# A change to a kernel

A Trainium2 kernel in raw Bass. Each change is traced through the code before it is run; then its result is given, and at the end why.

## The inputs

From the reference program:

~~~python
kernel_name = 'mk_audio_tower_d1_tok_audfeat512_r4_9cf363'
~~~

The reference program's inputs, by name, type and shape:

~~~text
x: float32 [64, 750, 2]
L0_tok_W: float32 [256, 128]
L0_tok_b: float32 [128]
L0_tok_gamma: float32 [128]
L0_tok_beta: float32 [128]
L0_attn_in_proj_w: float32 [384, 128]
L0_attn_in_proj_b: float32 [384]
L0_attn_out_proj_w: float32 [128, 128]
L0_attn_out_proj_b: float32 [128]
L0_attn_t: float32 [8]
L0_ffn_router_w: float32 [16, 128]
L0_ffn_gate_w: float32 [16, 128, 256]
L0_ffn_up_w: float32 [16, 128, 256]
L0_ffn_down_w: float32 [16, 256, 128]
~~~

## The kernel

This version passes the check below. Parts that the changes do not touch are left out, as marked.

~~~python
from contextlib import ExitStack
import numpy as np
import concourse.bass as bass
from concourse import mybir
F32 = mybir.dt.float32
U32 = mybir.dt.uint32
I32 = mybir.dt.int32
ALU = mybir.AluOpType
ACT = mybir.ActivationFunctionType
AX_X = mybir.AxisListType.X
P = 128
B = 64
S = 10
T = S // 2
D = 128
H = 8
DH = D // H
E = 16
F = 256
TOPK = 2
TOK = B * S
CHUNKS = S + 1
WROW = 2 * F + F
MAXB = TOK // P
NOV = (TOK * TOPK - E) // P
BLK = E + 1
ROWS = E * TOK
ROW = D + 3
TAIL = 4
NBUF = 4
FILL = 10
EPS_TOK = 1e-3
EPS_LN = 1e-5
FAR = -1e30
EARLY = 3
C_ID = 0
C_TRI = C_ID + P
C_ONE = C_TRI + P
C_HEAD = C_ONE + P
C_IOTA = C_HEAD + (2 * S - 1) * H
C_EBASE = C_IOTA + E
C_PAR = C_EBASE + E
C_DIST = C_PAR + P
C_THR = C_DIST + T * S
C_BLK = C_THR + MAXB - 1
C_DST = C_BLK + NOV
C_TOK = C_DST + TOPK * T
C_WQKV = C_TOK + T
C_WOUT = C_WQKV + 3 * D
C_WROUTE = C_WOUT + D
C_BQKV = C_WROUTE + E
C_END = C_BQKV + 3
# ... lines 53 to 70 left out
def audio_tower(nc, first, rows_d, gb, t_head, table, toks, expert_w, out):
    with ExitStack() as ctx:
        def sb(name, shape, dt=F32):
            return ctx.enter_context(nc.sbuf_tensor(name, shape, dt))
        def sem(name):
            return ctx.enter_context(nc.semaphore(name))
        ps = ctx.enter_context(nc.psum_tensor("ps", [P, 8, 512], F32))
# ... lines 78 to 82 left out
        zeros = sb("zeros", [P, P])
        gbo = sb("gbo", [P, 3, D])
        headT = sb("headT", [2, H])
        cst = sb("cst", [P, C_END])
# ... lines 87 to 101 left out
        bias = sb("bias", [2, T, S * H])
        prod = sb("prod", [P, T, S * P])
        sT = sb("sT", [S * H, T, P])
        mx = sb("mx", [P, 2, H])
        sc = sb("sc", [P, 2, S * H])
        ex = sb("ex", [P, 2, S * H])
        den = sb("den", [P, 2, H])
        rden = sb("rden", [P, 2, H])
        pn = sb("pn", [P, 2, S * H])
        v = sb("v", [P, S * D])
        prodv = sb("prodv", [P, T, S * D])
        oT = sb("oT", [P, T, P])
        h2 = sb("h2", [P, T, D])
        pay = sb("pay", [P, TOPK, T, ROW])
        x2T = sb("x2T", [P, T, P])
        top = sb("top", [P, T, 8])
        topi = sb("topi", [P, T, 8], U32)
        oh = sb("oh", [P, T, TOPK, E])
        mask = sb("mask", [P, T, E])
        cum = sb("cum", [P, T, E])
        chosen = sb("chosen", [1, E])
        ed = sb("ed", [P, T])
        ed1 = sb("ed1", [P, T])
        spick = sb("spick", [P, T, TOPK, E])
        slot = sb("slot", [P, T, TOPK], U32)
        ovm = sb("ovm", [1, E, MAXB - 1])
# ... lines 128 to 151 left out
        disp = nc.dram_tensor("disp", [ROWS, ROW], F32).ap()
        ybuf = nc.dram_tensor("ybuf", [TOPK * TOK, D], F32).ap()
# ... lines 154 to 159 left out
        zeros_set = sem("zeros_set")
# ... lines 161 to 167 left out
        h_ready = sem("h_ready")
        hb_ready = sem("hb_ready")
        xn_ready = sem("xn_ready")
# ... lines 171 to 177 left out
        v_ready = sem("v_ready")
# ... lines 179 to 183 left out
        scores_ps = sem("scores_ps")
        sub_ready = sem("sub_ready")
        exp_ready = sem("exp_ready")
        pn_ready = sem("pn_ready")
        pv_dve = sem("pv_dve")
        pv_pool = sem("pv_pool")
        o_ps = sem("o_ps")
        oT_ready = sem("oT_ready")
        a_ps = sem("a_ps")
# ... lines 193 to 196 left out
        x2_ready = sem("x2_ready")
        h2_ready = sem("h2_ready")
        x2T_ps = sem("x2T_ps")
        x2T_ready = sem("x2T_ready")
        lg_ps = sem("lg_ps")
        top_ready = sem("top_ready")
        ed_ready = sem("ed_ready")
        mask_ready = sem("mask_ready")
        rank_ps = sem("rank_ps")
        cnt_ps = sem("cnt_ps")
        slot_ready = sem("slot_ready")
# ... lines 208 to 231 left out
        ident = cst[:, C_ID:C_ID + P]
        outW = cst[:, C_WOUT:C_WOUT + D]
        routeW = cst[:, C_WROUTE:C_WROUTE + E]
        KEYS, QUERIES, VALUES = 0, 6, 3
        SCORES = (0, 1, 3, 4, 5)
        HEADS, ROUTE = 2, 6
        IDLE = 5
        FREED = 7
        QUAD = 32
        FIRST_HALF = 3
        KEY_ORDER = (0, 4, 1, 8, 5, 2, 9, 6, 3, 7)
        SPLIT = EARLY * P
        GATE, ROWS_T, RESULT = (0, 1, 3, 4), 5, (7, 2)
        FIRST_ROWS = (5, 7, 2)
        HALVES = ((0, 3), (3, T))
        ON_POOL = (1, 3, 4)
        def weighed(engine, i):
            before = sum(n < i for n in ON_POOL)
            if i in ON_POOL:
                engine.wait_ge(pv_pool, before + 1)
            else:
                engine.wait_ge(pv_dve, i + 1 - before)
        SENT_Y = BLK - TAIL
        def products(engine, i, a=0, b=S):
            q = ps[:, QUERIES, i * P:(i + 1) * P] if i < EARLY else qT[:, i * P - SPLIT:(i + 1) * P - SPLIT]
            return engine.tensor_tensor(
                prod[:, i, a * P:b * P].rearrange("p (k r b) -> p k r b", k=b - a, r=2),
                q.rearrange("p (r b) -> p r b", r=2).unsqueeze(1).broadcast_to([P, b - a, 2, B]),
                kT[:, a * B:b * B].rearrange("p (k b) -> p k b", k=b - a).unsqueeze(2)
                .broadcast_to([P, b - a, 2, B]), ALU.mult)
        def filled(t):
            return cst[:, C_EBASE:C_EBASE + E] if t == 0 else cum[:, t - 1, :]
        def weighted_values(engine, i):
            return engine.tensor_tensor(
                prodv[:, i, :].rearrange("p (n d) -> p n d", d=DH),
                v[:, :].rearrange("p (n d) -> p n d", d=DH),
                pn[:, i % 2, :].unsqueeze(2).broadcast_to([P, S * H, DH]), ALU.mult)
        def twice(t):
            return (xnT[:, 2 * t:2 * t + 2, :, :],
                    ps[:, t, P:2 * P].rearrange("p (r b) -> p r b", r=2).unsqueeze(2).broadcast_to([P, 2, 2, B]))
        def stream_ps(t):
            return ps[:, SCORES[t], 3 * P:3 * P + D]
        OVER_ROWS = 3
        def combined(t):
            return ps[:, (6, 1)[t // 4], (t % 4) * D:(t % 4 + 1) * D]
        block = ctx.enter_context(nc.Block())
        @block.sync
        def _(sp):
            sp.dma_start(xw[:, :], first).then_inc(in_first, 16)
            sp.dma_start(headT[:, :], t_head.partition_broadcast(2)).then_inc(in_head, 16)
            sp.wait_ge(s_blank, 2)
            sp.wait_ge(in_table, 16)
            sp.dma_start(disp.rearrange("(p n r) c -> p n (r c)", p=P, r=FILL),
                         blank[:, :, :].rearrange("p r c -> p (r c)").unsqueeze(1)
                         .broadcast_to([P, ROWS // P // FILL, FILL * ROW])).then_inc(s_filled, 16)
            for g in range(0, E, NBUF):
                sp.dma_start(expW[:, g * WROW:(g + NBUF) * WROW],
                             expert_w[:, g * WROW:(g + NBUF) * WROW]).then_inc(in_expert, 16)
            sp.dma_start(iota[:, :], toks.partition_broadcast(P)).then_inc(in_toks, 16)
            sp.wait_ge(zeros_set, 1)
            sp.dma_start(ybuf.rearrange("(p n) c -> p n c", p=P),
                         zeros[:, :].unsqueeze(1).broadcast_to([P, TOPK * T, D])).then_inc(y_clear, 16)
            sp.wait_ge(s_disp, 16 * T * TOPK)
            for u in range(NBUF):
                sp.dma_start(xs[:, u, :], disp[u * TOK:u * TOK + P, :]).then_inc(xs_in[u], 16)
            with sp.Fori(1, E // NBUF) as g:
                for u in range(NBUF):
                    row = sp.snap((g * NBUF + u) * TOK)
                    sp.wait_ge(xs_used, g * NBUF + (u - NBUF + 1))
                    sp.dma_start(xs[:, u, :], disp[bass.ds(row, P), :]).then_inc(xs_in[u], 16)
            sp.wait_ge(ctl_ready, 1)
            owner = sp.snap(sp.value_load(ctl[0:1, 1:2], min_val=0, max_val=E - 1) * WROW)
            sp.dma_start(expW[:, E * WROW:], expert_w[:, bass.ds(owner, WROW)]).then_inc(in_owner, 16)
            n_over = sp.value_load(ctl[0:1, 0:1], min_val=0, max_val=NOV)
            row = sp.value_load(ctl[0:1, 1 + NOV:2 + NOV], min_val=0, max_val=ROWS // P - 1) * P
            sp.wait_ge(xs_used, E - NBUF + 1)
            sp.dma_start(xs[:, 0, :], disp[bass.ds(row, P), :]).then_inc(xs_in[0], 16)
            for u in range(NBUF):
                sp.wait_ge(y_out[u], 16 * (SENT_Y // NBUF + (u < SENT_Y % NBUF)))
            yv = ybuf.rearrange("(p t j) c -> p t j c", p=P, j=TOPK)
            for n, (a, b) in enumerate(HALVES):
                sp.dma_start(yb[:, a:b, :, :], yv[:, a:b, :, :]).then_inc(yb_in[n], 16)
            with sp.If(n_over > 1):
                with sp.Fori(1, NOV) as i:
                    with sp.If(i < n_over):
                        row = sp.snap(sp.value_load(ctl[0:1, bass.ds(i + (1 + NOV), 1)],
                                                    min_val=0, max_val=ROWS // P - 1) * P)
                        sp.wait_ge(comb_ps, i + (TAIL - 1))
                        sp.dma_start(xs[:, 0, :], disp[bass.ds(row, P), :]).then_inc(xs_over, 16)
                        owner = sp.snap(sp.value_load(ctl[0:1, bass.ds(i + 1, 1)],
                                                      min_val=0, max_val=E - 1) * WROW)
                        sp.dma_start(expW[:, E * WROW:], expert_w[:, bass.ds(owner, WROW)]).then_inc(w_over, 16)
            sp.wait_ge(fin_ready, 1)
            sp.dma_start(out.rearrange("b (t r) d -> r b t d", r=2)[0], fin[0:B, :, :]).then_inc(s_out, 16)
            sp.wait_ge(s_out, 16 * 2)
        @block.gpsimd
        def _(pool):
            nc.gpsimd.memset(blank[:, :, :], 0.0).then_inc(s_blank, 1)
            pool.wait_ge(s_blank, 1)
            nc.gpsimd.memset(blank[:, :, D:ROW], float(4 * TOPK * TOK)).then_inc(s_blank, 1)
            pool.wait_ge(in_table, 16)
            pool.wait_ge(in_ln, 16)
            pool.wait_ge(h_ready, 2)
            nc.gpsimd.tensor_tensor(hb[:, :, :], h[:, :, :], gbo[:, 2, :].unsqueeze(1).broadcast_to([P, T, D]),
                                    ALU.add).then_inc(hb_ready, 1)
            pool.wait_ge(k_ready, 1)
            pool.wait_ge(q_ready, 1)
            for i in range(EARLY, T):
                products(nc.gpsimd, i).then_inc(prod_ready, 1)
            def weigh(i):
                pool.wait_ge(v_ready, 1)
                pool.wait_ge(pn_ready, i + 1)
                weighted_values(nc.gpsimd, i).then_inc(pv_pool, 1)
            def dispatch(t, j):
                if t == 0 and j == 0:
                    pool.wait_ge(s_filled, 16)
                pool.wait_ge(slot_ready, t + 1)
                pool.wait_ge(x2_copied if j else x2_ready, t + 1)
                nc.gpsimd.indirect_dma_start(
                    out=disp, out_offset=bass.IndirectOffsetOnAxis(ap=slot[:, t, j:j + 1], axis=0),
                    in_=pay[:, j, t, :], in_offset=None).then_inc(s_disp, 16)
            for i in ON_POOL:
                weigh(i)
            for t in range(T):
                for j in range(TOPK):
                    dispatch(t, j)
            def scatter(u, done):
                nc.gpsimd.indirect_dma_start(
                    out=ybuf, out_offset=bass.IndirectOffsetOnAxis(ap=yi[:, u:u + 1], axis=0),
                    in_=ys[:, u, :], in_offset=None, bounds_check=TOPK * TOK - 1,
                    oob_is_err=False).then_inc(done, 16)
            pool.wait_ge(y_clear, 16)
            with pool.Fori(0, SENT_Y // NBUF) as g:
                for u in range(NBUF):
                    pool.wait_ge(y_ready, g * NBUF + (u + 1))
                    pool.sem_inc(y_taken, 1)
                    scatter(u, y_out[u])
            for e in range(SENT_Y // NBUF * NBUF, SENT_Y):
                pool.wait_ge(y_ready, e + 1)
                scatter(e % NBUF, y_out[e % NBUF])
        @block.scalar
        def _(act):
            act.dma_start(rowB[:, :], rows_d).then_inc(in_rows, 16)
            act.dma_start(gbo[:, :, :].rearrange("p a d -> p (a d)"), gb.partition_broadcast(P)).then_inc(in_ln, 16)
            act.dma_start(cst[:, :], table).then_inc(in_table, 16)
            act.wait_ge(ones_set, 1)
            nc.scalar.preload_act_table_set("natural_log_exp_and_others")
            def inverse_deviation(n, kind, a, b):
                nc.scalar.activation(lnv[:, a:b], mv[:, a:b, 1], ACT.Ln,
                                     bias=eps[:, kind:kind + 1]).then_inc(ln_ready, 1)
                act.wait_ge(ln_ready, n)
                nc.scalar.activation(rstd[:, a:b], lnv[:, a:b], ACT.Exp, scale=-0.5).then_inc(rstd_ready, 1)
            act.wait_ge(eps_set, 2)
            for n in range(4):
                act.wait_ge(var_ready, n + 1)
                inverse_deviation(n + 1, n // 2, *HALVES[n % 2])
            act.wait_ge(in_table, 16)
            for t in range(0, T, 2):
                act.wait_ge(xnT_ps, t + 1)
                nc.scalar.copy(*twice(t)).then_inc(xnT_even, 1)
            act.wait_ge(qk_ps, 1)
            nc.scalar.activation(kT[:, :], ps[:, 0:2, :].rearrange("p a b -> p (a b)")[:, 0:TOK],
                                 ACT.Identity, bias=cst[:, C_BQKV + 1:C_BQKV + 2]).then_inc(k_ready, 1)
            act.wait_ge(qk_ps, 2)
            nc.scalar.copy(qT[:, :], ps[:, QUERIES + 1, 0:TOK - SPLIT]).then_inc(q_ready, 1)
            act.wait_ge(v_ps, 1)
            nc.scalar.copy(v[:, :], ps[:, VALUES:VALUES + 3, :].rearrange("p a b -> p (a b)")[:, 0:S * D]
                           ).then_inc(v_ready, 1)
            def exponent(i):
                act.wait_ge(sub_ready, i + 1)
                nc.scalar.activation(ex[:, i % 2, :], sc[:, i % 2, :], ACT.Exp).then_inc(exp_ready, 1)
            def take_scores(i):
                act.wait_ge(sT_ps, i + 1)
                nc.scalar.copy(sT[:, i, :], ps[0:S * H, SCORES[i], P:2 * P]).then_inc(sT_ready, 1)
            def take_heads(j):
                act.wait_ge(o_ps, j + 1)
                nc.scalar.activation(oT[:, j, :], ps[:, HEADS, 0:P], ACT.Identity,
                                     bias=cst[:, C_BQKV + 2:C_BQKV + 3]).then_inc(oT_ready, 1)
            def stream_deviation(t):
                act.wait_ge(stats_ready, t + 1)
                inverse_deviation(5 + t, 1, t, t + 1)
            def take_normal_T(t):
                act.wait_ge(x2T_ps, t + 1)
                nc.scalar.copy(x2T[:, t, :], ps[:, ROUTE, 0:P]).then_inc(x2T_ready, 1)
            def keep_stream(t):
                nc.scalar.copy(h2[:, t, :], stream_ps(t)).then_inc(h2_ready, 1)
                nc.scalar.copy(pay[:, 1, t, 0:D], pay[:, 0, t, 0:D]).then_inc(x2_copied, 1)
            def second_weight(t):
                act.wait_ge(top_ready, t + 1)
                nc.scalar.activation(ed[:, t:t + 1], top[:, t, 0:1], ACT.Exp, bias=top[:, t, 1:2],
                                     scale=-1.0).then_inc(ed_ready, 1)
            take_scores(0)
            take_scores(1)
            exponent(0)
            take_scores(2)
            exponent(1)
            take_scores(3)
            take_scores(4)
            exponent(2)
            take_heads(0)
            stream_deviation(0)
            exponent(3)
            take_normal_T(0)
            take_heads(1)
            keep_stream(0)
            stream_deviation(1)
            exponent(4)
            second_weight(0)
            take_normal_T(1)
            keep_stream(1)
            for j in range(2, T):
                take_heads(j)
                stream_deviation(j)
                second_weight(j - 1)
                take_normal_T(j)
                keep_stream(j)
            second_weight(T - 1)
            nc.scalar.activation(actw[:, :], ones[:, 0:1], ACT.Silu)
            def take_rows(b, src, e, bank=ROWS_T):
                act.wait_ge(xsT_ps, e + 1)
                nc.scalar.copy(xsT[:, b, :], ps[:, bank, 0:P]).then_inc(xsT_ready, 1)
                nc.scalar.copy(meta[:, bass.ds(e, 1), :].rearrange("p a c -> p (a c)"),
                               xs[:, src, D:ROW]).then_inc(xs_used, 1)
            def silu(b, e):
                act.wait_ge(g_ps, e + 1)
                nc.scalar.activation(sg[:, b, :], ps[:, GATE[b], 0:F], ACT.Silu).then_inc(sg_ready, 1)
            def take_result(b, n, e):
                act.wait_ge(y_ps, e + 1)
                nc.scalar.copy(yt[:, n, :], ps[:, RESULT[b], 0:D]).then_inc(yt_ready, 1)
            AHEAD = 3
            for e in range(AHEAD):
# ... lines 463 to 485 left out
        def _(dve):
            count = [0]
            def mark(ins):
                count[0] += 1
                ins.then_inc(dv, 1)
                return count[0]
            def need(step):
                dve.wait_ge(dv, step)
# ... lines 494 to 528 left out
            def normal(n, a, b):
                dve.wait_ge(rstd_ready, n)
                for t in range(a, b):
                    nc.vector.tensor_scalar(xn[:, t, :], h[:, t, :], mv[:, t, 0:1], rstd[:, t:t + 1],
                                            ALU.subtract, ALU.mult).then_inc(xn_ready, 1)
# ... lines 534 to 559 left out
            for i in range(EARLY):
                for a in range(0, S, S // 2):
                    products(nc.vector, i, a, a + S // 2).then_inc(prod_first, 1)
            def minus_max(i):
                b = i % 2
                dve.wait_ge(scores_ps, i + 1)
                s = ps[:, SCORES[i], 0:S * H].rearrange("p (k h) -> p k h", h=H)
                need(mark(nc.vector.tensor_reduce(mx[:, b, :], s.rearrange("p k h -> p h k"), AX_X, ALU.max)))
                nc.vector.tensor_tensor(
                    sc[:, b, :].rearrange("p (k h) -> p k h", h=H), s,
                    mx[:, b, :].unsqueeze(1).broadcast_to([P, S, H]), ALU.subtract).then_inc(sub_ready, 1)
            def stream_stats(t):
                dve.wait_ge(a_ps, t + 1)
                need(mark(nc.vector.bn_stats(stats[:, t, :], stream_ps(t))))
                nc.vector.bn_aggr(mv[:, t, :], stats[:, t, :]).then_inc(stats_ready, 1)
            def normalised(t):
                dve.wait_ge(rstd_ready, 5 + t)
                nc.vector.tensor_scalar(pay[:, 0, t, 0:D], stream_ps(t), mv[:, t, 0:1], rstd[:, t:t + 1],
                                        ALU.subtract, ALU.mult).then_inc(x2_ready, 1)
            def softmax_and_slots(i, t):
                soft, place = i < T, t >= 0
                if place:
                    dve.wait_ge(ed_ready, t + 1)
                    one = mark(nc.vector.tensor_scalar(ed1[:, t:t + 1], ed[:, t:t + 1], 1.0, None, ALU.add))
                if soft:
                    b = i % 2
                    dve.wait_ge(exp_ready, i + 1)
                    total = mark(nc.vector.tensor_reduce(den[:, b, :], ex[:, b, :].rearrange("p (k h) -> p h k", h=H),
                                                         AX_X, ALU.add))
                if place:
                    need(one)
                    best = mark(nc.vector.reciprocal(pay[:, 0, t, D + 1:D + 2], ed1[:, t:t + 1]))
                    dve.wait_ge(rank_ps, t + 1)
                    picked = mark(nc.vector.tensor_tensor(
                        spick[:, t, :, :], oh[:, t, :, :],
                        ps[:, SCORES[t], 2 * P:2 * P + E].unsqueeze(1).broadcast_to([P, TOPK, E]), ALU.mult))
                if soft:
                    need(total)
                    inverse = mark(nc.vector.reciprocal(rden[:, b, :], den[:, b, :]))
                if place:
                    need(best)
                    mark(nc.vector.tensor_tensor(pay[:, 1, t, D + 1:D + 2], ed[:, t:t + 1], pay[:, 0, t, D + 1:D + 2],
                                                 ALU.mult))
                    need(picked)
                    mark(nc.vector.tensor_tensor(cum[:, t, :], filled(t), mask[:, t, :], ALU.add))
                    with nc.allow_low_precision(reason="one whole number below 2**24 among zeros"):
                        nc.vector.tensor_reduce(slot[:, t, :], spick[:, t, :, :], AX_X,
                                                ALU.add).then_inc(slot_ready, 1)
                if soft:
                    need(inverse)
                    if i >= 2:
                        weighed(dve, i - 2)
                    nc.vector.tensor_tensor(
                        pn[:, b, :].rearrange("p (k h) -> p k h", h=H),
                        ex[:, b, :].rearrange("p (k h) -> p k h", h=H),
                        rden[:, b, :].unsqueeze(1).broadcast_to([P, S, H]), ALU.mult).then_inc(pn_ready, 1)
            def weigh(i):
                dve.wait_ge(v_ready, 1)
                dve.wait_ge(pn_ready, i + 1)
                weighted_values(nc.vector, i).then_inc(pv_dve, 1)
            def route(i):
                dve.wait_ge(lg_ps, i + 1)
                lg = ps[:, ROUTE, P:P + E]
                nc.vector.max(top[:, i, :], lg).then_inc(top_ready, 1)
                dve.wait_ge(top_ready, i + 1)
                need(mark(nc.vector.max_index(topi[:, i, :], top[:, i, :], lg)))
                need(mark(nc.vector.tensor_tensor(
                    oh[:, i, :, :], cst[:, C_IOTA:C_IOTA + E].unsqueeze(1).broadcast_to([P, TOPK, E]),
                    topi[:, i, 0:TOPK].unsqueeze(2).broadcast_to([P, TOPK, E]), ALU.is_equal)))
                nc.vector.tensor_tensor(mask[:, i, :], oh[:, i, 0, :], oh[:, i, 1, :], ALU.add).then_inc(mask_ready, 1)
            def soften(i):
                softmax_and_slots(i, -1)
            def place(t):
                softmax_and_slots(T, t)
            minus_max(0)
            minus_max(1)
            soften(0)
            weigh(0)
            minus_max(2)
            soften(1)
            soften(2)
            weigh(2)
            stream_stats(0)
            minus_max(3)
            normalised(0)
            soften(3)
            stream_stats(1)
            minus_max(4)
            route(0)
            normalised(1)
            soften(4)
            place(0)
            stream_stats(2)
            route(1)
            normalised(2)
            place(1)
            stream_stats(3)
            route(2)
            normalised(3)
            place(2)
            stream_stats(4)
            route(3)
            normalised(4)
            place(3)
            route(4)
            place(4)
            dve.wait_ge(cnt_ps, 1)
            cnt = ps[0:1, ROUTE, P + 2 * E:P + 3 * E]
            need(mark(nc.vector.tensor_tensor(chosen[:, :], cnt, cst[0:1, C_EBASE:C_EBASE + E], ALU.subtract)))
            need(mark(nc.vector.tensor_tensor(ovm[:, :, :], chosen[:, :].unsqueeze(2).broadcast_to([1, E, MAXB - 1]),
                                              cst[0:1, C_THR:C_BLK].unsqueeze(1).broadcast_to([1, E, MAXB - 1]),
# ... lines 671 to 690 left out
            def gated(b, e):
                dve.wait_ge(sg_ready, e + 1)
                nc.vector.tensor_tensor(hid[:, b, :, :].rearrange("p c s -> p (c s)"), sg[:, b, :],
                                        ps[:, GATE[b], F:2 * F], ALU.mult).then_inc(hid_ready, 1)
            def result(b, u, e):
                dve.wait_ge(y_ps, e + 1)
                nc.vector.tensor_copy(yi[:, u:u + 1], meta[:, bass.ds(e, 1), 0:1].rearrange("p a c -> p (a c)"))
                nc.vector.tensor_scalar(ys[:, u, :], ps[:, RESULT[b], 0:D],
                                        meta[:, bass.ds(e, 1), 1:2].rearrange("p a c -> p (a c)"), None,
                                        ALU.mult).then_inc(y_ready, 1)
# ... lines 701 to 706 left out
            def finish(n, e):
                if not isinstance(e, int) or e >= NBUF:
                    dve.wait_ge(y_out[n], (e - n) * (16 // NBUF))
                result(n % 2, n, e)
# ... lines 711 to 745 left out
        def _(pe):
            mm = nc.tensor.matmul
            def keep_clock(n, bank=IDLE):
                for _ in range(n):
                    mm(ps[:, bank, 0:P], zeros[:, :], zeros[:, :], start=True, stop=True)
# ... lines 751 to 769 left out
            def values(k):
                return mm(ps[:, VALUES + k // 4, (k % 4) * D:(k % 4 + 1) * D],
                          xnT[:, k, :, :].rearrange("p r b -> p (r b)"),
                          cst[:, C_WQKV + 2 * D:C_WQKV + 3 * D], start=True, stop=True)
# ... lines 774 to 785 left out
            def scores(i, first=0, end=S):
                if first == 0:
                    if i == 0:
                        pe.wait_ge(bias_ready, 1)
                        pe.wait_ge(k_ready, 1)
                    if i == 2:
                        pe.wait_ge(v_ready, 1)
                    for g in range(0, S * H, QUAD):
                        m = min(QUAD, S * H - g)
                        mm(ps[g:g + m, SCORES[i], P:2 * P], bias[:, i, g:g + m], cst[0:2, C_PAR:C_PAR + P],
                           start=True, stop=False)
                    if i >= EARLY:
                        pe.wait_ge(prod_ready, i + 1 - EARLY)
                for n in range(first, end):
                    k = KEY_ORDER[n]
                    if i < EARLY and n in (0, FIRST_HALF):
                        pe.wait_ge(prod_first, 2 * i + (1 if n == 0 else 2))
                    g = k * H // QUAD * QUAD
                    m = min(QUAD, S * H - g)
                    w = C_HEAD + (S - 1) * H - (k * H - g)
                    last = mm(ps[g:g + m, SCORES[i], P:2 * P], cst[:, w:w + m], prod[:, i, k * P:(k + 1) * P],
                              start=False, stop=k in (3, 7, 9))
                if end == S:
                    last.then_inc(sT_ps, 1)
            def scores_T(i):
                pe.wait_ge(sT_ready, i + 1)
                nc.tensor.transpose(ps[:, SCORES[i], 0:S * H], sT[:, i, :],
                                    cst[0:S * H, C_ID:C_ID + S * H]).then_inc(scores_ps, 1)
            def heads_T(i):
                weighed(pe, i)
                if i >= 1:
                    pe.wait_ge(oT_ready, i)
                for k in range(S):
                    last = mm(ps[:, HEADS, 0:P], prodv[:, i, k * D:(k + 1) * D], ident,
                              start=(k == 0), stop=(k == S - 1))
                last.then_inc(o_ps, 1)
            def stream(i):
                if i == 0:
                    pe.wait_ge(hb_ready, 1)
                pe.wait_ge(sub_ready, i + 1)
                mm(stream_ps(i), ident, hb[:, i, :], start=True, stop=False)
            def project(i):
                pe.wait_ge(oT_ready, i + 1)
                mm(stream_ps(i), oT[:, i, :], outW, start=False, stop=True).then_inc(a_ps, 1)
            def normal_T(i):
                pe.wait_ge(x2_ready, i + 1)
                nc.tensor.transpose(ps[:, ROUTE, 0:P], pay[:, 0, i, 0:D], ident).then_inc(x2T_ps, 1)
            def logits(i):
                pe.wait_ge(x2T_ready, i + 1)
                mm(ps[:, ROUTE, P:P + E], x2T[:, i, :], routeW, start=True, stop=True).then_inc(lg_ps, 1)
            def first_rows(i):
                if i >= 1:
                    pe.wait_ge(slot_ready, i)
                pe.wait_ge(x2_ready, i + 1)
                pe.wait_ge(h2_ready, i + 1)
                mm(ps[:, SCORES[i], 2 * P:2 * P + E], cst[:, C_ONE:C_ONE + P], filled(i), start=True, stop=False)
            def ranks(i):
                o = ps[:, SCORES[i], 2 * P:2 * P + E]
                pe.wait_ge(mask_ready, i + 1)
                mm(o, cst[:, C_TRI:C_TRI + P], mask[:, i, :], start=False, stop=True).then_inc(rank_ps, 1)
            scores(0)
            scores(1)
            scores_T(0)
            scores(2)
            scores_T(1)
            scores(3)
            scores_T(2)
            scores(4)
            scores_T(3)
            scores_T(4)
            stream(0)
            heads_T(0)
            project(0)
            stream(1)
            heads_T(1)
            normal_T(0)
            project(1)
            logits(0)
            for j in range(2, T):
                stream(j)
                heads_T(j)
                first_rows(j - 2)
                ranks(j - 2)
                normal_T(j - 1)
                project(j)
                logits(j - 1)
            keep_clock(3, FREED)
            first_rows(T - 2)
            ranks(T - 2)
            keep_clock(4, FREED)
            normal_T(T - 1)
            keep_clock(2, FREED)
            logits(T - 1)
            keep_clock(4, FREED)
            first_rows(T - 1)
            ranks(T - 1)
            keep_clock(4, FREED)
            pe.wait_ge(slot_ready, T)
            mm(ps[:, ROUTE, P + 2 * E:P + 3 * E], cst[:, C_ONE:C_ONE + P], filled(T),
               start=True, stop=True).then_inc(cnt_ps, 1)
            keep_clock(16)
            pe.wait_ge(in_expert, 16 * (E // NBUF))
            def rows_T(src, e, landed, count, bank=ROWS_T):
                pe.wait_ge(landed, count)
                nc.tensor.transpose(ps[:, bank, 0:P], xs[:, src, 0:D], ident).then_inc(xsT_ps, 1)
            def gate_up(b, e, w):
                pe.wait_ge(xsT_ready, e + 1)
                for c in range(4):
                    last = mm(ps[:, GATE[b], c * P:(c + 1) * P],
                              expW[:, w * WROW + c * P:w * WROW + (c + 1) * P], xsT[:, b, :], start=True, stop=True)
                last.then_inc(g_ps, 1)
            def down(b, r, e, w):
# ... lines 898 to 901 left out
                last.then_inc(y_ps, 1)
            def combine(n, made, first=False):
                pe.wait_ge(yt_ready, made)
                pe.wait_ge(comb_ready, made)
# ... lines 906 to 943 left out
_ARGS = ["first", "rows", "gb", "t_head", "table", "toks", "expert_w"]
def kernel(x, L0_tok_W, L0_tok_b, L0_tok_gamma, L0_tok_beta, L0_attn_in_proj_w, L0_attn_in_proj_b,
# ... lines 946 to 953 left out
    ex = [a(_np.asarray(L0_ffn_gate_w).transpose(1, 0, 2)),
          a(_np.asarray(L0_ffn_up_w).transpose(1, 0, 2)),
          a(_np.asarray(L0_ffn_down_w).reshape(E, 2, P, D).transpose(2, 0, 1, 3).reshape(P, E, 2 * D))]
# ... lines 957 to 971 left out
    for name in _ARGS:
        v = a(data[name])
        arrays[name + "_dram"] = v
        args.append(nc.dram_tensor(name + "_dram", v.shape, _mybir.dt.from_np(v.dtype), kind="ExternalInput").ap())
    out = nc.dram_tensor("out_dram", (B, S, D), _mybir.dt.float32, kind="ExternalOutput").ap()
# ... lines 977 to 980 left out
~~~

## The check

Each version is built for the chip and then run in the instruction-level simulator with its race detector on. The run must end, and the outputs must be finite and agree with the reference within bounds. A version can fail by a data race, a semaphore race, a deadlock, NaN or inf, wrong values, a read of memory that it has not written, or a refusal by the build. The simulator fills memory that was never written with NaN and refuses most reads of bytes that still belong to an earlier tile.

## Change 1, to the kernel above

~~~diff
--- before.py
+++ after.py
@@ -32,7 +32,7 @@
 EPS_TOK = 1e-3
 EPS_LN = 1e-5
 FAR = -1e30
-EARLY = 3
+EARLY = 2
 C_ID = 0
 C_TRI = C_ID + P
 C_ONE = C_TRI + P
@@ -104,10 +104,8 @@
         sT = sb("sT", [S * H, T, P])
         mx = sb("mx", [P, 2, H])
         sc = sb("sc", [P, 2, S * H])
-        ex = sb("ex", [P, 2, S * H])
         den = sb("den", [P, 2, H])
         rden = sb("rden", [P, 2, H])
-        pn = sb("pn", [P, 2, S * H])
         v = sb("v", [P, S * D])
         prodv = sb("prodv", [P, T, S * D])
         oT = sb("oT", [P, T, P])
@@ -118,10 +116,10 @@
         topi = sb("topi", [P, T, 8], U32)
         oh = sb("oh", [P, T, TOPK, E])
         mask = sb("mask", [P, T, E])
-        cum = sb("cum", [P, T, E])
+        rest = sb("rest", [P, P])
         chosen = sb("chosen", [1, E])
         ed = sb("ed", [P, T])
-        ed1 = sb("ed1", [P, T])
+        lnw = sb("lnw", [P, T])
         spick = sb("spick", [P, T, TOPK, E])
         slot = sb("slot", [P, T, TOPK], U32)
         ovm = sb("ovm", [1, E, MAXB - 1])
@@ -184,9 +182,7 @@
         scores_ps = sem("scores_ps")
         sub_ready = sem("sub_ready")
         exp_ready = sem("exp_ready")
-        pn_ready = sem("pn_ready")
         pv_dve = sem("pv_dve")
-        pv_pool = sem("pv_pool")
         o_ps = sem("o_ps")
         oT_ready = sem("oT_ready")
         a_ps = sem("a_ps")
@@ -201,6 +197,9 @@
         lg_ps = sem("lg_ps")
         top_ready = sem("top_ready")
         ed_ready = sem("ed_ready")
+        lnw_ready = sem("lnw_ready")
+        weight_ready = sem("weight_ready")
+        rest_ready = sem("rest_ready")
         mask_ready = sem("mask_ready")
         rank_ps = sem("rank_ps")
         cnt_ps = sem("cnt_ps")
@@ -234,23 +233,16 @@
         routeW = cst[:, C_WROUTE:C_WROUTE + E]
         KEYS, QUERIES, VALUES = 0, 6, 3
         SCORES = (0, 1, 3, 4, 5)
-        HEADS, ROUTE = 2, 6
+        HEADS, ROUTE = 2, (6, 7)
         IDLE = 5
-        FREED = 7
+        FREED = 2
         QUAD = 32
         FIRST_HALF = 3
         KEY_ORDER = (0, 4, 1, 8, 5, 2, 9, 6, 3, 7)
         SPLIT = EARLY * P
-        GATE, ROWS_T, RESULT = (0, 1, 3, 4), 5, (7, 2)
+        GATE, ROWS_T, RESULT = (1, 3, 4, 0), 5, (7, 2)
         FIRST_ROWS = (5, 7, 2)
         HALVES = ((0, 3), (3, T))
-        ON_POOL = (1, 3, 4)
-        def weighed(engine, i):
-            before = sum(n < i for n in ON_POOL)
-            if i in ON_POOL:
-                engine.wait_ge(pv_pool, before + 1)
-            else:
-                engine.wait_ge(pv_dve, i + 1 - before)
         SENT_Y = BLK - TAIL
         def products(engine, i, a=0, b=S):
             q = ps[:, QUERIES, i * P:(i + 1) * P] if i < EARLY else qT[:, i * P - SPLIT:(i + 1) * P - SPLIT]
@@ -259,21 +251,18 @@
                 q.rearrange("p (r b) -> p r b", r=2).unsqueeze(1).broadcast_to([P, b - a, 2, B]),
                 kT[:, a * B:b * B].rearrange("p (k b) -> p k b", k=b - a).unsqueeze(2)
                 .broadcast_to([P, b - a, 2, B]), ALU.mult)
-        def filled(t):
-            return cst[:, C_EBASE:C_EBASE + E] if t == 0 else cum[:, t - 1, :]
-        def weighted_values(engine, i):
-            return engine.tensor_tensor(
-                prodv[:, i, :].rearrange("p (n d) -> p n d", d=DH),
-                v[:, :].rearrange("p (n d) -> p n d", d=DH),
-                pn[:, i % 2, :].unsqueeze(2).broadcast_to([P, S * H, DH]), ALU.mult)
+        def count_ps():
+            return ps[:, SCORES[0], 2 * P:2 * P + E]
+        def weights_ps(i):
+            return ps[:, SCORES[i], 0:S * H]
         def twice(t):
             return (xnT[:, 2 * t:2 * t + 2, :, :],
                     ps[:, t, P:2 * P].rearrange("p (r b) -> p r b", r=2).unsqueeze(2).broadcast_to([P, 2, 2, B]))
         def stream_ps(t):
             return ps[:, SCORES[t], 3 * P:3 * P + D]
-        OVER_ROWS = 3
+        OVER_ROWS = 4
         def combined(t):
-            return ps[:, (6, 1)[t // 4], (t % 4) * D:(t % 4 + 1) * D]
+            return ps[:, (6, 3)[t // 4], (t % 4) * D:(t % 4 + 1) * D]
         block = ctx.enter_context(nc.Block())
         @block.sync
         def _(sp):
@@ -331,27 +320,22 @@
             nc.gpsimd.memset(blank[:, :, D:ROW], float(4 * TOPK * TOK)).then_inc(s_blank, 1)
             pool.wait_ge(in_table, 16)
             pool.wait_ge(in_ln, 16)
-            pool.wait_ge(h_ready, 2)
+            pool.wait_ge(xn_ready, T)
             nc.gpsimd.tensor_tensor(hb[:, :, :], h[:, :, :], gbo[:, 2, :].unsqueeze(1).broadcast_to([P, T, D]),
                                     ALU.add).then_inc(hb_ready, 1)
             pool.wait_ge(k_ready, 1)
             pool.wait_ge(q_ready, 1)
             for i in range(EARLY, T):
                 products(nc.gpsimd, i).then_inc(prod_ready, 1)
-            def weigh(i):
-                pool.wait_ge(v_ready, 1)
-                pool.wait_ge(pn_ready, i + 1)
-                weighted_values(nc.gpsimd, i).then_inc(pv_pool, 1)
             def dispatch(t, j):
                 if t == 0 and j == 0:
                     pool.wait_ge(s_filled, 16)
                 pool.wait_ge(slot_ready, t + 1)
+                pool.wait_ge(weight_ready, TOPK * t + j + 1)
                 pool.wait_ge(x2_copied if j else x2_ready, t + 1)
                 nc.gpsimd.indirect_dma_start(
                     out=disp, out_offset=bass.IndirectOffsetOnAxis(ap=slot[:, t, j:j + 1], axis=0),
                     in_=pay[:, j, t, :], in_offset=None).then_inc(s_disp, 16)
-            for i in ON_POOL:
-                weigh(i)
             for t in range(T):
                 for j in range(TOPK):
                     dispatch(t, j)
@@ -389,6 +373,8 @@
             for t in range(0, T, 2):
                 act.wait_ge(xnT_ps, t + 1)
                 nc.scalar.copy(*twice(t)).then_inc(xnT_even, 1)
+            nc.scalar.activation(rest[:, :], cst[:, C_TRI:C_TRI + P], ACT.Identity, bias=cst[:, C_ONE:C_ONE + 1],
+                                 scale=-1.0).then_inc(rest_ready, 1)
             act.wait_ge(qk_ps, 1)
             nc.scalar.activation(kT[:, :], ps[:, 0:2, :].rearrange("p a b -> p (a b)")[:, 0:TOK],
                                  ACT.Identity, bias=cst[:, C_BQKV + 1:C_BQKV + 2]).then_inc(k_ready, 1)
@@ -399,7 +385,7 @@
                            ).then_inc(v_ready, 1)
             def exponent(i):
                 act.wait_ge(sub_ready, i + 1)
-                nc.scalar.activation(ex[:, i % 2, :], sc[:, i % 2, :], ACT.Exp).then_inc(exp_ready, 1)
+                nc.scalar.activation(weights_ps(i), sc[:, i % 2, :], ACT.Exp).then_inc(exp_ready, 1)
             def take_scores(i):
                 act.wait_ge(sT_ps, i + 1)
                 nc.scalar.copy(sT[:, i, :], ps[0:S * H, SCORES[i], P:2 * P]).then_inc(sT_ready, 1)
@@ -412,40 +398,59 @@
                 inverse_deviation(5 + t, 1, t, t + 1)
             def take_normal_T(t):
                 act.wait_ge(x2T_ps, t + 1)
-                nc.scalar.copy(x2T[:, t, :], ps[:, ROUTE, 0:P]).then_inc(x2T_ready, 1)
+                nc.scalar.copy(x2T[:, t, :], ps[:, ROUTE[t % 2], 0:P]).then_inc(x2T_ready, 1)
             def keep_stream(t):
                 nc.scalar.copy(h2[:, t, :], stream_ps(t)).then_inc(h2_ready, 1)
                 nc.scalar.copy(pay[:, 1, t, 0:D], pay[:, 0, t, 0:D]).then_inc(x2_copied, 1)
-            def second_weight(t):
+            def weight_sum(t):
                 act.wait_ge(top_ready, t + 1)
                 nc.scalar.activation(ed[:, t:t + 1], top[:, t, 0:1], ACT.Exp, bias=top[:, t, 1:2],
                                      scale=-1.0).then_inc(ed_ready, 1)
+                act.wait_ge(ed_ready, t + 1)
+                nc.scalar.activation(lnw[:, t:t + 1], ed[:, t:t + 1], ACT.Ln,
+                                     bias=cst[:, C_ONE:C_ONE + 1]).then_inc(lnw_ready, 1)
+            def weights(t):
+                act.wait_ge(lnw_ready, t + 1)
+                nc.scalar.activation(pay[:, 0, t, D + 1:D + 2], lnw[:, t:t + 1], ACT.Exp,
+                                     scale=-1.0).then_inc(weight_ready, 1)
+                act.wait_ge(weight_ready, TOPK * t + 1)
+                nc.scalar.activation(pay[:, 1, t, D + 1:D + 2], ed[:, t:t + 1], ACT.Copy,
+                                     scale=pay[:, 0, t, D + 1:D + 2]).then_inc(weight_ready, 1)
             take_scores(0)
+            exponent(0)
             take_scores(1)
-            exponent(0)
             take_scores(2)
             exponent(1)
-            take_scores(3)
-            take_scores(4)
             exponent(2)
             take_heads(0)
+            take_scores(3)
             stream_deviation(0)
+            take_heads(1)
             exponent(3)
             take_normal_T(0)
-            take_heads(1)
+            take_scores(4)
+            stream_deviation(1)
             keep_stream(0)
-            stream_deviation(1)
+            take_heads(2)
+            take_normal_T(1)
             exponent(4)
-            second_weight(0)
-            take_normal_T(1)
+            weight_sum(0)
+            stream_deviation(2)
+            weights(0)
             keep_stream(1)
-            for j in range(2, T):
+            for j in range(3, T):
                 take_heads(j)
+                take_normal_T(j - 1)
+                weight_sum(j - 2)
                 stream_deviation(j)
-                second_weight(j - 1)
-                take_normal_T(j)
-                keep_stream(j)
-            second_weight(T - 1)
+                weights(j - 2)
+                keep_stream(j - 1)
+            weight_sum(T - 2)
+            take_normal_T(T - 1)
+            weights(T - 2)
+            keep_stream(T - 1)
+            weight_sum(T - 1)
+            weights(T - 1)
             nc.scalar.activation(actw[:, :], ones[:, 0:1], ACT.Silu)
             def take_rows(b, src, e, bank=ROWS_T):
                 act.wait_ge(xsT_ps, e + 1)
@@ -576,50 +581,27 @@
                 dve.wait_ge(rstd_ready, 5 + t)
                 nc.vector.tensor_scalar(pay[:, 0, t, 0:D], stream_ps(t), mv[:, t, 0:1], rstd[:, t:t + 1],
                                         ALU.subtract, ALU.mult).then_inc(x2_ready, 1)
-            def softmax_and_slots(i, t):
-                soft, place = i < T, t >= 0
-                if place:
-                    dve.wait_ge(ed_ready, t + 1)
-                    one = mark(nc.vector.tensor_scalar(ed1[:, t:t + 1], ed[:, t:t + 1], 1.0, None, ALU.add))
-                if soft:
-                    b = i % 2
-                    dve.wait_ge(exp_ready, i + 1)
-                    total = mark(nc.vector.tensor_reduce(den[:, b, :], ex[:, b, :].rearrange("p (k h) -> p h k", h=H),
-                                                         AX_X, ALU.add))
-                if place:
-                    need(one)
-                    best = mark(nc.vector.reciprocal(pay[:, 0, t, D + 1:D + 2], ed1[:, t:t + 1]))
-                    dve.wait_ge(rank_ps, t + 1)
-                    picked = mark(nc.vector.tensor_tensor(
-                        spick[:, t, :, :], oh[:, t, :, :],
-                        ps[:, SCORES[t], 2 * P:2 * P + E].unsqueeze(1).broadcast_to([P, TOPK, E]), ALU.mult))
-                if soft:
-                    need(total)
-                    inverse = mark(nc.vector.reciprocal(rden[:, b, :], den[:, b, :]))
-                if place:
-                    need(best)
-                    mark(nc.vector.tensor_tensor(pay[:, 1, t, D + 1:D + 2], ed[:, t:t + 1], pay[:, 0, t, D + 1:D + 2],
-                                                 ALU.mult))
-                    need(picked)
-                    mark(nc.vector.tensor_tensor(cum[:, t, :], filled(t), mask[:, t, :], ALU.add))
-                    with nc.allow_low_precision(reason="one whole number below 2**24 among zeros"):
-                        nc.vector.tensor_reduce(slot[:, t, :], spick[:, t, :, :], AX_X,
-                                                ALU.add).then_inc(slot_ready, 1)
-                if soft:
-                    need(inverse)
-                    if i >= 2:
-                        weighed(dve, i - 2)
-                    nc.vector.tensor_tensor(
-                        pn[:, b, :].rearrange("p (k h) -> p k h", h=H),
-                        ex[:, b, :].rearrange("p (k h) -> p k h", h=H),
-                        rden[:, b, :].unsqueeze(1).broadcast_to([P, S, H]), ALU.mult).then_inc(pn_ready, 1)
+            softened = {}
+            def soften(i):
+                b = i % 2
+                dve.wait_ge(exp_ready, i + 1)
+                need(mark(nc.vector.tensor_reduce(den[:, b, :], weights_ps(i).rearrange("p (k h) -> p h k", h=H),
+                                                  AX_X, ALU.add)))
+                need(mark(nc.vector.reciprocal(rden[:, b, :], den[:, b, :])))
+                softened[i] = mark(nc.vector.tensor_tensor(
+                    weights_ps(i).rearrange("p (k h) -> p k h", h=H),
+                    weights_ps(i).rearrange("p (k h) -> p k h", h=H),
+                    rden[:, b, :].unsqueeze(1).broadcast_to([P, S, H]), ALU.mult))
             def weigh(i):
                 dve.wait_ge(v_ready, 1)
-                dve.wait_ge(pn_ready, i + 1)
-                weighted_values(nc.vector, i).then_inc(pv_dve, 1)
+                need(softened[i])
+                nc.vector.tensor_tensor(
+                    prodv[:, i, :].rearrange("p (n d) -> p n d", d=DH),
+                    v[:, :].rearrange("p (n d) -> p n d", d=DH),
+                    weights_ps(i).unsqueeze(2).broadcast_to([P, S * H, DH]), ALU.mult).then_inc(pv_dve, 1)
             def route(i):
                 dve.wait_ge(lg_ps, i + 1)
-                lg = ps[:, ROUTE, P:P + E]
+                lg = ps[:, ROUTE[i % 2], P:P + E]
                 nc.vector.max(top[:, i, :], lg).then_inc(top_ready, 1)
                 dve.wait_ge(top_ready, i + 1)
                 need(mark(nc.vector.max_index(topi[:, i, :], top[:, i, :], lg)))
@@ -627,35 +609,40 @@
                     oh[:, i, :, :], cst[:, C_IOTA:C_IOTA + E].unsqueeze(1).broadcast_to([P, TOPK, E]),
                     topi[:, i, 0:TOPK].unsqueeze(2).broadcast_to([P, TOPK, E]), ALU.is_equal)))
                 nc.vector.tensor_tensor(mask[:, i, :], oh[:, i, 0, :], oh[:, i, 1, :], ALU.add).then_inc(mask_ready, 1)
-            def soften(i):
-                softmax_and_slots(i, -1)
             def place(t):
-                softmax_and_slots(T, t)
+                dve.wait_ge(rank_ps, t + 1)
+                need(mark(nc.vector.tensor_tensor(spick[:, t, :, :], oh[:, t, :, :],
+                                                  count_ps().unsqueeze(1).broadcast_to([P, TOPK, E]), ALU.mult)))
+                with nc.allow_low_precision(reason="one whole number below 2**24 among zeros"):
+                    nc.vector.tensor_reduce(slot[:, t, :], spick[:, t, :, :], AX_X, ALU.add).then_inc(slot_ready, 1)
             minus_max(0)
-            minus_max(1)
             soften(0)
             weigh(0)
+            minus_max(1)
             minus_max(2)
             soften(1)
+            weigh(1)
+            stream_stats(0)
             soften(2)
+            normalised(0)
             weigh(2)
-            stream_stats(0)
             minus_max(3)
-            normalised(0)
+            stream_stats(1)
             soften(3)
-            stream_stats(1)
+            normalised(1)
+            weigh(3)
+            route(0)
             minus_max(4)
-            route(0)
-            normalised(1)
+            stream_stats(2)
             soften(4)
+            normalised(2)
+            weigh(4)
             place(0)
-            stream_stats(2)
             route(1)
-            normalised(2)
+            stream_stats(3)
             place(1)
-            stream_stats(3)
+            normalised(3)
             route(2)
-            normalised(3)
             place(2)
             stream_stats(4)
             route(3)
@@ -664,7 +651,7 @@
             route(4)
             place(4)
             dve.wait_ge(cnt_ps, 1)
-            cnt = ps[0:1, ROUTE, P + 2 * E:P + 3 * E]
+            cnt = ps[0:1, SCORES[0], 2 * P:2 * P + E]
             need(mark(nc.vector.tensor_tensor(chosen[:, :], cnt, cst[0:1, C_EBASE:C_EBASE + E], ALU.subtract)))
             need(mark(nc.vector.tensor_tensor(ovm[:, :, :], chosen[:, :].unsqueeze(2).broadcast_to([1, E, MAXB - 1]),
                                               cst[0:1, C_THR:C_BLK].unsqueeze(1).broadcast_to([1, E, MAXB - 1]),
@@ -812,7 +799,7 @@
                 nc.tensor.transpose(ps[:, SCORES[i], 0:S * H], sT[:, i, :],
                                     cst[0:S * H, C_ID:C_ID + S * H]).then_inc(scores_ps, 1)
             def heads_T(i):
-                weighed(pe, i)
+                pe.wait_ge(pv_dve, i + 1)
                 if i >= 1:
                     pe.wait_ge(oT_ready, i)
                 for k in range(S):
@@ -822,68 +809,81 @@
             def stream(i):
                 if i == 0:
                     pe.wait_ge(hb_ready, 1)
-                pe.wait_ge(sub_ready, i + 1)
+                pe.wait_ge(pv_dve, i + 1)
                 mm(stream_ps(i), ident, hb[:, i, :], start=True, stop=False)
             def project(i):
                 pe.wait_ge(oT_ready, i + 1)
                 mm(stream_ps(i), oT[:, i, :], outW, start=False, stop=True).then_inc(a_ps, 1)
             def normal_T(i):
                 pe.wait_ge(x2_ready, i + 1)
-                nc.tensor.transpose(ps[:, ROUTE, 0:P], pay[:, 0, i, 0:D], ident).then_inc(x2T_ps, 1)
+                nc.tensor.transpose(ps[:, ROUTE[i % 2], 0:P], pay[:, 0, i, 0:D], ident).then_inc(x2T_ps, 1)
             def logits(i):
                 pe.wait_ge(x2T_ready, i + 1)
-                mm(ps[:, ROUTE, P:P + E], x2T[:, i, :], routeW, start=True, stop=True).then_inc(lg_ps, 1)
-            def first_rows(i):
-                if i >= 1:
-                    pe.wait_ge(slot_ready, i)
-                pe.wait_ge(x2_ready, i + 1)
-                pe.wait_ge(h2_ready, i + 1)
-                mm(ps[:, SCORES[i], 2 * P:2 * P + E], cst[:, C_ONE:C_ONE + P], filled(i), start=True, stop=False)
+                mm(ps[:, ROUTE[i % 2], P:P + E], x2T[:, i, :], routeW, start=True, stop=True).then_inc(lg_ps, 1)
+            def first_rows():
+                pe.wait_ge(x2_ready, 1)
+                pe.wait_ge(h2_ready, 1)
+                mm(count_ps(), cst[:, C_ONE:C_ONE + P], cst[:, C_EBASE:C_EBASE + E], start=True, stop=False,
+                   skip_group_check=True)
             def ranks(i):
-                o = ps[:, SCORES[i], 2 * P:2 * P + E]
                 pe.wait_ge(mask_ready, i + 1)
-                mm(o, cst[:, C_TRI:C_TRI + P], mask[:, i, :], start=False, stop=True).then_inc(rank_ps, 1)
+                mm(count_ps(), cst[:, C_TRI:C_TRI + P], mask[:, i, :], start=False, stop=True,
+                   skip_group_check=True).then_inc(rank_ps, 1)
+            def later_rows(i):
+                if i == 0:
+                    pe.wait_ge(rest_ready, 1)
+                pe.wait_ge(slot_ready, i + 1)
+                return mm(count_ps(), rest[:, :], mask[:, i, :], start=False, stop=True, skip_group_check=True)
             scores(0)
-            scores(1)
+            scores(1, 0, 3)
             scores_T(0)
-            scores(2)
+            scores(1, 3, S)
+            scores(2, 0, 3)
             scores_T(1)
-            scores(3)
+            scores(2, 3, S)
+            scores(3, 0, 3)
             scores_T(2)
-            scores(4)
-            scores_T(3)
-            scores_T(4)
             stream(0)
             heads_T(0)
+            scores(3, 3, 6)
             project(0)
+            scores(3, 6, S)
             stream(1)
+            scores_T(3)
             heads_T(1)
+            scores(4, 0, 4)
+            project(1)
             normal_T(0)
-            project(1)
+            scores(4, 4, S)
             logits(0)
+            scores_T(4)
             for j in range(2, T):
                 stream(j)
                 heads_T(j)
-                first_rows(j - 2)
-                ranks(j - 2)
+                if j == 3:
+                    first_rows()
+                if j == 4:
+                    later_rows(0)
+                if j >= 3:
+                    ranks(j - 3)
+                project(j)
                 normal_T(j - 1)
-                project(j)
                 logits(j - 1)
-            keep_clock(3, FREED)
-            first_rows(T - 2)
-            ranks(T - 2)
+            later_rows(1)
+            ranks(2)
             keep_clock(4, FREED)
             normal_T(T - 1)
             keep_clock(2, FREED)
             logits(T - 1)
+            later_rows(2)
+            ranks(3)
             keep_clock(4, FREED)
-            first_rows(T - 1)
-            ranks(T - 1)
+            later_rows(3)
+            ranks(4)
             keep_clock(4, FREED)
-            pe.wait_ge(slot_ready, T)
-            mm(ps[:, ROUTE, P + 2 * E:P + 3 * E], cst[:, C_ONE:C_ONE + P], filled(T),
-               start=True, stop=True).then_inc(cnt_ps, 1)
-            keep_clock(16)
+            later_rows(4).then_inc(cnt_ps, 1)
+            keep_clock(16, FREED)
+            pe.wait_ge(h2_ready, T)
             pe.wait_ge(in_expert, 16 * (E // NBUF))
             def rows_T(src, e, landed, count, bank=ROWS_T):
                 pe.wait_ge(landed, count)
~~~

### Trace

1. The diff, in order.
   - `EARLY = 2`: moves SPLIT to 256 and moves the query/product split.
   - Buffers: `ex`, `pn`, `cum`, `ed1` go; `rest` [128,128] and `lnw` [128,5] come.
   - Semaphores: `pn_ready`, `pv_pool` go; `lnw_ready`, `weight_ready`, `rest_ready` come.
   - Banks: ROUTE becomes (6,7), FREED 2, GATE (1,3,4,0), OVER_ROWS 4, and `combined` uses (6,3).
   - Pool: waits `xn_ready, T` for `hb`, loses `weigh`, gains `weight_ready` waits.
   - ACT: computes `rest`, exponentials go into PSUM, routing weights go through Ln and Exp, new order.
   - DVE: softmax in place in PSUM, all five `weigh`, shorter `place`.
   - PE: split scores, one running count in bank 0, a `h2_ready, T` wait before the experts.

2. EARLY. Early queries fill 256 columns of bank 6; the late copy `ps[:, QUERIES + 1, 0:TOK - SPLIT]` is 384 columns, inside one bank. `prod_first` reaches 4, and `scores(1, 3, S)` waits 2*1+2 = 4. Pool makes products 2, 3, 4, so `prod_ready` reaches 3; `scores(4)` waits 5-2 = 3. The query matmuls and the `qT` shape are left out. The counts agree.

3. Split scores. In `scores(3, 0, 3)`, `(3, 3, 6)`, `(3, 6, S)` only the first emits the bias matmuls with start=True, and only the last increments `sT_ps`. Does an interleaved start clear an open group? Between the pieces PE writes banks 3 (`scores_T(2)`), 0, 2 and 1, while scores 3 sits in bank 4. During scores 4 (bank 5) it writes banks 1 and 6. The Trainium skill's PSUM page says `first_mm` clears only its own bank's bits, so nothing is lost.

4. Exponentials in PSUM. `exponent(i)` writes `weights_ps(i)` after `sub_ready`, so both DVE reads of the scores are complete. `soften(i)` waits `exp_ready`, then reduce, reciprocal and in-place multiply are chained by `need(mark(...))`; `weigh` needs `softened[i]`. Each DVE op has at most one PSUM input (`rden` and `v` are SBUF), and 4-byte outputs to PSUM are allowed. PE returns to that bank with `stream(i)`, now behind `pv_dve, i + 1`. No two engines meet there.

5. Two-deep buffers. `minus_max(2)` overwrites `sc[:,0]` after `soften(0)` saw `exp_ready` 1; `minus_max(3)` follows `soften(1)`; `minus_max(4)` follows `soften(2)`. `rden[:,0]` is rewritten in `soften(2)` after `weigh(0)` waited for `softened[0]`. These close.

6. Deadlock, by running the three queues.
   - ACT `exponent(0)` needs `minus_max(0)`, from `scores_T(0)`, from `take_scores(0)`. `take_scores(1)` needs `scores(1, 3, S)`, after `scores_T(0)`. `exponent(2)` needs `scores_T(2)` (after `take_scores(2)`) and `minus_max(2)`, which stands before `soften(1)`.
   - `take_heads(0)` releases `project(0)`, then `scores(3, 6, S)` and `take_scores(3)`. That frees `scores_T(3)` and `heads_T(1)` for `take_heads(1)`; `exponent(3)` needs `minus_max(3)`, after `normalised(0)`, which `stream_deviation(0)` already supplied.
   - `take_normal_T(0)` follows `project(1)`; `take_scores(4)` needs only `scores(4, 4, S)`, which precedes `logits(0)`. `take_heads(2)` then has `scores_T(4)` and `pv_dve` 3; `exponent(4)` follows `route(0)` and `minus_max(4)`.
   - At j=3, `take_normal_T(2)` needs `first_rows` (`h2_ready` 1, given by `keep_stream(0)`), `ranks(0)` (mask 1) and `normalised(2)`. At j=4, `later_rows(0)` needs `place(0)`, already fed by rank 1, and `ranks(1)` needs `route(1)`.
   - Tail: `stream_deviation(4)` needs `place(2)`, whose `ranks(2)` follows `logits(3)`, fed by `take_normal_T(3)` earlier in ACT order. `weight_sum(3)` needs `route(3)`, fed by `logits(3)`; `take_normal_T(4)` then has `normalised(4)`. `logits(4)`, `ranks(3)`, `ranks(4)` and `later_rows(4)` follow one another. No cycle appears.

7. The running count. `first_rows` starts bank 0 columns 256:272 after `x2_ready` 1 and `h2_ready` 1, so the stream data beside it has been read. `ranks(0)` adds tri·mask0; `place(0)` reads after `rank_ps` 1; `later_rows(0)` waits `slot_ready` 1, raised by the reduce behind the needed `spick` multiply; it adds (1-tri)·mask0, leaving ones·mask0; `ranks(1)` follows. Last trip: `later_rows(4)` leaves EBASE plus all masks, and DVE subtracts EBASE as before. Does another start=True hit bank 0 in between? `keep_clock` here uses bank 2 and streams use the other banks. Same sums as the `cum` route.

8. `rest`: ACT writes it after `in_table`, as bias minus tri; the old scheme's use of C_ONE as the summing matrix requires ones there. PE waits `rest_ready` 1 before the first use. Closed.

9. ROUTE banks. Bank 7 held late queries: the copy to `qT` precedes `q_ready`, Pool products and `scores(2)` on PE, long before `normal_T(1)`. Bank 6 held early queries, read by DVE before its `x2_ready` increments. Reuse: `normal_T(2)` waits `x2_ready` 3, and `normalised(2)` follows `route(0)`; `normalised(3)` follows `route(1)`; `normalised(4)` follows `route(2)`. ACT's reads are covered by `x2T_ready` in `logits`. Ordered.

10. FREED = 2 is the HEADS bank. The first `keep_clock(4, FREED)` follows `project(4)`, which waited `oT_ready` 5, so ACT has finished bank 2.

11. Routing weights. `ed`, then `lnw`, then pay column D+1 of copy 0, then copy 1, each behind its own semaphore: `ed_ready` t+1, `lnw_ready` t+1, `weight_ready` 2t+1. ScalarE applies scale before bias, so Ln sees ed+1 and Exp(-ln) is 1/(1+ed). All increments come from ACT in order; `dispatch(t, j)` waits 2t+j+1. A `[P,1]` scale operand is legal on ACTIVATE. `keep_stream(t)` always follows `take_normal_T(t)`, so `pay` and the stream are final. Removing the DVE weights leaves no unwaited reader.

12. `hb` now waits for `xn_ready` 5. Each normalised tile reads final `h`, so all of `h` is written.

13. Expert banks. The change is one consistent renaming 0→1, 1→3, 3→4, 4→0, applied to GATE, OVER_ROWS and `combined` alike. Could GATE[3] in bank 0 meet the DVE read of `cnt`? That read heads DVE's expert part, before any `gated`. The PE lines ordering the fourth `gate_up` after a `hid_ready` are left out, so this stays open but improbable. First rows use banks 5, 7, 2: `h2_ready` T covers 5, mask 4 covers 7. Bank 1 is covered by `h2_ready`.

14. Forecast: no fault found on printed lines. The riskiest new access is the accumulated count in bank 0, read between additions; `pe.wait_ge(slot_ready, i + 1)` with `dve.wait_ge(rank_ps, t + 1)` closes it. Residual risk is the unseen expert order and an operand check of the builder. A pass is expected.

Verdict before the run: it passes the check (chance of passing: 80 in 100).

### Result

The version passed the check. It also gave the right result on a Trainium2 chip.

## Why change 1 passed

A near version failed with a data race:

~~~text
PsumBankConflict: PSUM bank conflict (core 0): PE WRITE(ps) and the earlier Activation READ(ps) both use PSUM bank 5, partitions 0-31, and nothing orders them: the earlier instruction is Activation instruction #73 and engine PE is only synchronized with Activation instructions through #70.
Prior Instruction I-487 : ACT TensorCopy out=[dt.float32@h2_set+512:[[640, 128], [1, 128]]] in=[dt.float32@ps_set+2944:[[4096, 128], [1, 128]]]  update:S[h2_ready]++1
[cut]
~~~

From that version to this one:

~~~diff
--- before.py
+++ after.py
@@ -883,5 +883,6 @@
             keep_clock(4, FREED)
             later_rows(4).then_inc(cnt_ps, 1)
-            keep_clock(16)
+            keep_clock(16, FREED)
+            pe.wait_ge(h2_ready, T)
             pe.wait_ge(in_expert, 16 * (E // NBUF))
             def rows_T(src, e, landed, count, bank=ROWS_T):
~~~

The tightest place is PSUM bank 5 at the end of routing. `SCORES[4]` is 5, so `keep_stream(4)` reads bank 5 on ACT in `nc.scalar.copy(h2[:, t, :], stream_ps(t)).then_inc(h2_ready, 1)`.

In the original kernel `first_rows(T - 1)` waited `h2_ready` 5 before `keep_clock(16)` wrote `IDLE` = 5. Change 1's single `first_rows()` waits only for `h2_ready` 1, so that protection is gone. Two lines replace it: `keep_clock(16, FREED)` moves the dummy matmuls to bank 2, and `pe.wait_ge(h2_ready, T)` orders the later row transposes (`ROWS_T` and `FIRST_ROWS[0]` are 5).

The near version lacks both. Its message names an ACT read of `ps_set+2944` = 5·512 + 384, written to `h2_set+512` = 4·128: exactly `keep_stream(4)`. "Only synchronized ... through #70" fits `take_normal_T(4)`, followed by the two `weights(3)` activations and then #73. The PE write is cut from the message; it is likely the first matmul of `keep_clock(16)`.

The rule comes from the message and the Trainium skill's PSUM page: two engines on one bank and quadrant need an order, even at different columns. Bank 2 is free because `project(4)` waited `oT_ready` 5.

The trace in hindsight. The forecast was right. Step 13 decided it, with "`h2_ready` T covers 5"; steps 7 and 10 put `keep_clock` in bank 2, free after `oT_ready` 5. The trace never singled out the `keep_clock(16)` move, and step 14 ranked the bank 0 count as riskiest instead.

Step 3 is false in "0, 2 and 1": `scores(3, 6, S)` is issued before `stream(1)`, so between the pieces of scores 3 PE writes only banks 3, 0 and 2. Its conclusion stands.

Step 8 inferred the table's ones, and step 13 left the expert order open, both on left-out lines. The pass and the chip run settle these for the tested inputs.

To carry over. When a change removes a late wait such as `h2_ready` T from PE's path, list every later PE write to the bank that ACT still reads, dummy clock matmuls included, and find the wait or bank move that now orders each.
